# A change to a kernel

A Trainium2 kernel in raw Bass. Each change is traced through the code before it is run; then its result is given, and at the end why.

## The inputs

The reference program's inputs, by name, type and shape:

~~~text
x: float32 [6250, 64]
src: int32 [206250]
dst: int32 [206250]
edge_attr_48: float32 [206250, 48]
edge_type_3: int32 [206250]
L0_gnn_u: float32 [1, 16]
L0_gnn_W1: float32 [112, 256]
L0_gnn_b1: float32 [256]
L0_gnn_W2: float32 [256, 64]
L0_gnn_b2: float32 [64]
L1_gnn_W: float32 [128, 64]
L1_gnn_b: float32 [64]
L2_gnn_W_att: float32 [64, 512]
L2_gnn_att_src: float32 [8, 64]
L2_gnn_att_dst: float32 [8, 64]
L2_gnn_bias_att: float32 [64]
L2_gnn_W1: float32 [64, 128]
L2_gnn_b1: float32 [128]
L2_gnn_W2: float32 [128, 64]
L2_gnn_b2: float32 [64]
L2_gnn_ln1_g: float32 [64]
L2_gnn_ln1_b: float32 [64]
L2_gnn_ln2_g: float32 [64]
L2_gnn_ln2_b: float32 [64]
L3_gnn_W_rel: float32 [3, 64, 64]
L3_gnn_W_self: float32 [64, 64]
L3_gnn_b_self: float32 [64]
~~~

## The kernel

This version passes the check below. Parts that the changes do not touch are left out, as marked.

~~~python
import concourse.bass as bass
from concourse import mybir
from contextlib import ExitStack
f32, i32, bf16 = mybir.dt.float32, mybir.dt.int32, mybir.dt.bfloat16
ALU = mybir.AluOpType
ACT = mybir.ActivationFunctionType
X = mybir.AxisListType.X
P = 128
D = 64
FE = 48
# ... lines 11 to 17 stand in the diff
BIG = 1e30
LN_EPS = 1e-5
def rows_of(n):
    a = n // 16 * 16
    return [(0, a), (a, n)] if a < n else [(0, n)]
class Chain:
    def __init__(self, nc, ctx, name, loops=0):
        self.sem = {k: ctx.enter_context(nc.semaphore(f"{name}_{k}")) for k in ("c", "hw", "sw")}
        self.pace = ctx.enter_context(nc.semaphore(f"{name}_pace"))
        self.loops, self.steps, self.prev = loops, [], None
    def end(self):
        kind = self.steps[-1][2]
        total = sum(1 if k == "c" else 16 * n for _, _, k, n in self.steps if k == kind)
        return self.sem[kind], total * self.loops + 1 if self.loops else total
    def add(self, engine, fn, kind="c", n=1):
        self.steps.append((engine, fn, kind, n))
    def run(self, engine, eng):
        total = {"c": 0, "hw": 0, "sw": 0}
        for _, _, kind, n in self.steps:
            total[kind] += 1 if kind == "c" else 16 * n
        if not any(s[0] == engine for s in self.steps):
            return
        if self.steps[0][0] == engine and self.prev:
            eng.wait_ge(*self.prev.end())
        if self.loops:
            assert self.steps[-1][2] == "c"
            if self.steps[0][0] == engine:
                eng.sem_inc(self.sem["c"], 1)
# ... lines 46 to 51 left out
    def _body(self, engine, eng, i, total, credit):
        count = {"c": credit, "hw": 0, "sw": 0}
        before = "c"
        for e, fn, kind, n in self.steps:
            if e == engine and (count[before] or credit):
                eng.wait_ge(self.sem[before], i * total[before] + count[before])
                if self.loops and engine == "tensor":
                    eng.sem_inc(self.pace, 1)
            if e == engine:
                done = fn(eng, i)
                for d in done if isinstance(done, list) else [done]:
                    d.then_inc(self.sem[kind], 1 if kind == "c" else 16)
            count[kind] += 1 if kind == "c" else 16 * n
            before = kind
def build(nc, x, src, dst, edge_attr, edge_type, w0a, b0a, w0b, b0b, w1, b1, watt, att_s, att_d, batt, wf1, bf1, wf2,
          bf2, g1, be1, g2, be2, w3, b3, out):
    N, E = x.shape[0], src.shape[0]
    T = -(-E // (P * 2 * HALF)) * 2 * HALF
    EP = P * T
    J = -(-(N + 1) // (P * JB)) * JB
    NP = P * J
    HI = NP // P
# ... lines 74 to 83 left out
    h1_d = dram("h1_table", [NP, D])
    as_d = dram("att_src_table", [NP, HEADS])
    hw_d = dram("att_feature_table", [NP, HD])
    y3_d = dram("relation_table", [3 * NP, D])
    run_d = dram("running_sums", [EP, D])
# ... lines 89 to 95 left out
    def per_edge(t):
        return t[0:EP, :].rearrange("(p t) f -> p t f", t=T)
    top = ExitStack()
    with top:
        def sb(name, shape, dt=f32, ctx=top):
            return ctx.enter_context(nc.sbuf_tensor(name, shape, dt))
        def sem(name):
            return top.enter_context(nc.semaphore(name))
        ps = [top.enter_context(nc.psum_tensor(f"bank{b}", [P, 512], f32)) for b in range(8)]
# ... lines 105 to 108 left out
        src_i = sb("src_i", [P, T], i32)
        same = sb("same_dst", [P, T])
        ident = sb("ident", [P, P])
# ... lines 112 to 118 left out
        run = [sb(f"run{h}", [P, HALF, D]) for h in range(2)]
        idx = [sb(f"idx{h}", [P, HALF], i32) for h in range(2)]
        mask = [sb(f"mask{h}", [P, HALF]) for h in range(2)]
        def bc(ap, shape):
            return ap.to_broadcast(shape)
        def normalise(ch, dst_t, src_t, tmp, relu=True, gain=None, shift=None):
# ... lines 125 to 128 left out
            ch.add(V, lambda e, i: e.tensor_scalar(st[:, :], st[:, :], 1.0 / D, None, ALU.mult))
            ch.add(V, lambda e, i: e.tensor_tensor(dst_t[:, :, :], src_t[:, :, :], bc(s3, full), ALU.subtract))
            ch.add(V, lambda e, i: e.tensor_tensor(tmp[:, :, :], dst_t[:, :, :], dst_t[:, :, :], ALU.mult))
            ch.add(V, lambda e, i: e.tensor_reduce(st2[:, :], tmp[:, :, :], X, ALU.add))
            ch.add(V, lambda e, i: e.tensor_scalar(st2[:, :], st2[:, :], 1.0 / D, LN_EPS, ALU.mult, ALU.add))
            ch.add("scalar", lambda e, i: e.activation(st2[:, :], st2[:, :], ACT.Sqrt))
            ch.add(V, lambda e, i: e.reciprocal(st2[:, :], st2[:, :]))
            ch.add(V, lambda e, i: e.tensor_tensor(dst_t[:, :, :], dst_t[:, :, :], bc(q3, full), ALU.mult))
            if relu:
                ch.add(V, lambda e, i: e.tensor_scalar(dst_t[:, :, :], dst_t[:, :, :], 0.0, None, ALU.max))
            if gain is not None:
                ch.add(V, lambda e, i: e.tensor_tensor(dst_t[:, :, :], dst_t[:, :, :],
                                                       bc(gain[:, :].unsqueeze(1), full), ALU.mult))
                ch.add(V, lambda e, i: e.tensor_tensor(dst_t[:, :, :], dst_t[:, :, :],
                                                       bc(shift[:, :].unsqueeze(1), full), ALU.add))
        def stage(*chains):
            for a, b in zip(chains, chains[1:]):
                b.prev = a
            with nc.Block() as block:
                for name in ("sync", "gpsimd", "scalar", "vector", "tensor"):
                    def body(e, name=name):
                        for ch in chains:
                            ch.run(name, e)
                    getter = {"sync": block.sync, "gpsimd": block.gpsimd, "scalar": block.scalar,
                              "vector": block.vector, "tensor": block.tensor}[name]
                    getter(body)
# ... lines 155 to 162 stand in the diff
        iota = sb("iota_row", [P, P], f32, l0)
        lower = sb("strict_lower", [P, P], f32, l0)
        upper = sb("strict_upper", [P, P], f32, l0)
        dumprow = sb("dump_row", [P, 1], f32, l0)
        ones = sb("ones", [P, 1], f32, l0)
        zero = sb("zero", [P, 1024], f32, l0)
        c0 = ExitStack()
        dst_i = sb("dst_i", [P, T], i32, c0)
        dtmp = sb("dst_tmp", [P, T], i32, c0)
        edge_d = sb("edge_of_runs", [P, 3], i32, c0)
# ... lines 173 to 175 left out
        def load_runs(e, tile, flat):
            body = flat[0:(P - 1) * T].rearrange("(p t) -> p t", t=T)
            d = [e.dma_start(tile[a:b, :], body[a:b, :]) for a, b in rows_of(P - 1)]
            return d + [e.dma_start(tile[P - 1:P, 0:TAILE], flat[(P - 1) * T:E].unsqueeze(0))]
        def node_rows(e, tile, flat, back=False):
            body = flat[0:PN * J, :].rearrange("(p j) f -> p j f", j=J)
            pairs = [(tile[a:b, :, :], body[a:b, :, :]) for a, b in rows_of(PN)]
            pairs.append((tile[PN:PN + 1, 0:TAILN, :], flat[PN * J:N, :].unsqueeze(0)))
            return [e.dma_start(b, a) if back else e.dma_start(a, b) for a, b in pairs]
        ch = chain("setup")
        def clear(e, i):
            e.memset(xs[:, :, :], 0.0)
            e.memset(src_i[:, :], 0)
            e.memset(dst_i[:, :], N)
            e.memset(src0[:, :], N)
# ... lines 191 to 229 left out
        def constants(e, i):
            e.iota(iota[:, :], [[1, P]], base=0, channel_multiplier=0, allow_small_or_imprecise_dtypes=True)
            e.iota(dumprow[:, :], [[0, 1]], base=DUMP, channel_multiplier=1, allow_small_or_imprecise_dtypes=True)
            e.iota(link[:, :, :], [[1, J], [J, P]], base=0, channel_multiplier=0, allow_small_or_imprecise_dtypes=True)
            e.affine_select(out=ident[:, :], in_=ident[:, :], compare_op=ALU.not_equal, fill=1.0, base=0,
                            pattern=[[-1, P]], channel_multiplier=1)
            e.affine_select(out=lower[:, :], in_=lower[:, :], compare_op=ALU.is_gt, fill=0.0, base=0,
# ... lines 237 to 241 left out
        def same_a(e, i):
            e.tensor_tensor(same[:, 1:T], dst_i[:, 1:T], dst_i[:, 0:T - 1], ALU.is_equal)
            e.tensor_tensor(same[:, 0:1], dst_i[:, 0:1], prev_d[:, :], ALU.is_equal)
            e.tensor_copy(edge_f[:, :], edge_d[:, :])
            e.tensor_copy(first_i[:, :], dst_i[:, 0:1])
            e.tensor_copy(last_f[:, :], dst_i[:, T - 1:T])
            e.tensor_copy(src0f[:, :], src0[:, :])
# ... lines 249 to 253 left out
        ch.add(V, lambda e, i: e.tensor_tensor(prevf[:, :], edge_f[:, 1:2], edge_f[:, 2:3], ALU.is_equal))
        ch.add(V, lambda e, i: e.scalar_tensor_tensor(linkf[:, :], edge_f[:, 1:2], 1.0, prevf[:, :], ALU.add,
                                                      ALU.mult))
        ch.add(V, lambda e, i: e.tensor_scalar(linkf[:, :], linkf[:, :], -1.0, None, ALU.add))
# ... lines 258 to 274 stand in the diff
                                         "hist_added", "dup", "targets", "val_free", "pace"))
            s_add = [sem(f"l0_acc{k}") for k in range(NACC)]
            s_init, s_tail = sem("l0_init"), sem("l0_tail")
            LOOPS = T // (2 * HALF)
            attr_v = edge_attr[0:P * TF, :].rearrange("(p t) f -> p t f", t=TF)
            with nc.Block() as block:
                @block.sync
# ... lines 282 to 288 stand in the diff
                            e.wait_ge(s_tail, 16)
                            e.dma_start(attr[h][0:REST, HALF - 1, :], edge_attr[P * TF:E, :]).then_inc(s_tail, 16)
                            e.wait_ge(s_tail, 32)
                            e.dma_start(attr[h][:, 0:HALF - 1, :], attr_v[:, t0:TF, :]).then_inc(s_attr[h], 16)
                        else:
                            e.dma_start(attr[h][:, :, :], attr_v[:, bass.ds(t0, HALF), :]).then_inc(s_attr[h], 16)
                    if LOOPS > 1:
                        with e.Fori(0, LOOPS - 1) as i:
                            load(i, 0)
                            load(i, 1)
                    load(LOOPS - 1, 0)
# ... lines 300 to 342 stand in the diff
                        e.memset(val[h][:, :, :], 0.0)
                        last = e.memset(attr[h][:, :, :], 0.0)
# ... lines 345 to 402 stand in the diff
                    e.sem_inc(s_vfree, 1)
                    e.sem_inc(s_tgt, 2)
                    for k in range(NACC):
                        e.dma_start(acc_d[k][0:1, :], zero[0:1, 0:D]).then_inc(s_add[k], 16)
                    with e.Fori(0, LOOPS) as i:
# ... lines 408 to 414 stand in the diff
                                e.sem_inc(s_acc, 1)
                                e.indirect_dma_start(acc_d[k], bass.IndirectOffsetOnAxis(ap=idx[h][:, r:r + 1], axis=0),
                                                     val[h][:, r, :], None, compute_op=ALU.add).then_inc(s_add[k], 16)
                                if r == NACC - 1:
                                    e.sem_inc(s_vfree, 1)
                    for k in range(NACC):
                        e.wait_ge(s_add[k], 16 * (LOOPS * (2 * HALF // NACC) + 1))
        with ExitStack() as ctx:
            cum = sb("cum", [P, P], f32, ctx)
            before = sb("before", [P, 1], f32, ctx)
# ... lines 425 to 429 left out
            both = sb("both", [P, J, D + FE], f32, ctx)
            bothj = sb("both_step", [P, JB, D + FE], f32, ctx)
            ct = sb("both_t", [D + FE, JB * P], f32, ctx)
            ht = sb("hidden_t", [P, 2, JB * P], f32, ctx)
            w0a_s = sb("w0a", [D + FE, 256], f32, ctx)
# ... lines 435 to 492 left out
            lp.add("scalar", untranspose(ct, D + FE))
            def up0(e, i):
                for c in range(2):
                    for b, (lo, hi) in enumerate(((0, 512), (512, JB * P))):
                        last = e.matmul(ps[2 + 2 * c + b][:, 0:hi - lo], w0a_s[:, c * P:(c + 1) * P], ct[:, lo:hi],
# ... lines 498 to 500 left out
            def relu0(e, i):
                for c in range(2):
                    for b, (lo, hi) in enumerate(((0, 512), (512, JB * P))):
                        last = e.activation(ht[:, c, lo:hi], ps[2 + 2 * c + b][:, 0:hi - lo], ACT.Relu,
# ... lines 505 to 507 left out
            def down0(e, i):
                for j in range(JB):
                    for c in range(2):
                        last = e.matmul(ps[6][:, j * D:(j + 1) * D], ht[:, c, j * P:(j + 1) * P], w0b_s[:, c, :],
# ... lines 512 to 514 left out
            def tiles(bank, n=JB, w=D):
                return ps[bank][:, 0:n * w].rearrange("p (j f) -> p j f", f=w)
            lp.add(V, lambda e, i: e.tensor_tensor(xs[:, bass.ds(i * JB, JB), :], xs[:, bass.ds(i * JB, JB), :],
                                                   tiles(6), ALU.add))
            ch2 = chain("norm1")
            normalise(ch2, hs, xs, part)
# ... lines 521 to 594 stand in the diff
                        e.dma_start(per_edge(run_d)[:, h:h + 1, :], hs[:, 0:1, :]).then_inc(s_st[h], 16)
                    for h in range(2):
                        e.wait_ge(s_st[h], 16)
                    with e.Fori(0, LP) as i:
# ... lines 599 to 605 stand in the diff
        def collect(ch, res, table, tail, w):
            ch.add("gpsimd", lambda e, i: [
                e.indirect_dma_start(res[:, j, :], None, table,
                                     bass.IndirectOffsetOnAxis(ap=last_i[:, j:j + 1], axis=0)) for j in range(J)],
                   "sw", J)
            ch.add("vector", lambda e, i: e.tensor_tensor(res[:, :, :], res[:, :, :],
                                                          bc(nonempty[:, :].unsqueeze(2), [P, J, w]), ALU.mult))
            per = 512 // w
            def carry(e, i):
                for j in range(J):
                    last = e.matmul(ps[j // per][:, (j % per) * w:(j % per + 1) * w], link[:, j, :], tail,
                                    start=True, stop=True)
                return last
            ch.add("tensor", carry)
            def fold(e, i):
                for b in range(-(-J // per)):
                    n = min(per, J - b * per)
                    last = e.tensor_tensor(res[:, b * per:b * per + n, :], res[:, b * per:b * per + n, :],
                                           ps[b][:, 0:n * w].rearrange("p (j f) -> p j f", f=w), ALU.add)
                return last
# ... lines 626 to 632 stand in the diff
            neigh = sb("neigh", [P, J, D], f32, ctx)
            pair = sb("pair", [P, JB, 2 * D], f32, ctx)
            pt = sb("pair_t", [P, JB * P], f32, ctx)
            w1_s = sb("w1", [P, D], f32, ctx)
# ... lines 637 to 641 left out
            collect(ch, neigh, run_d, run[1][:, HALF - 1, :], D)
            ch.add(V, lambda e, i: e.tensor_tensor(neigh[:, :, :], neigh[:, :, :],
                                                   bc(rdeg[:, :].unsqueeze(2), [P, J, D]), ALU.mult))
            lp = chain("dense1", J // JB)
            def join(e, i):
                e.tensor_copy(pair[:, :, 0:D], hs[:, bass.ds(i * JB, JB), :])
                return e.tensor_copy(pair[:, :, D:2 * D], neigh[:, bass.ds(i * JB, JB), :])
# ... lines 649 to 651 left out
            def dense1(e, i):
                for j in range(JB):
                    last = e.matmul(ps[2][:, j * D:(j + 1) * D], pt[:, j * P:(j + 1) * P], w1_s[:, :],
# ... lines 655 to 657 left out
            lp.add(V, lambda e, i: e.tensor_tensor(tmp7[:, :, :], tiles(2), bc(b1_s[:, :].unsqueeze(1), [P, JB, D]),
# ... lines 659 to 708 left out
        alpha = sb("alpha", [P, T, HEADS], f32, att)
        selfw = sb("self_weight", [P, J, HEADS], f32, att)
        with ExitStack() as ctx:
            rows8 = [sb(f"logit_rows{h}", [P, HALF, HEADS], f32, ctx) for h in range(2)]
            s_g = [sem(f"l2a_rows{h}") for h in range(2)]
            s_idx, s_use, s_pace = sem("l2a_staged"), sem("l2a_used"), sem("l2a_pace")
            LP = T // (2 * HALF)
            with nc.Block() as block:
                @block.scalar
                def _(e):
                    with e.Fori(0, LP) as i:
                        for h in range(2):
                            hh = i * 2 + h
                            e.wait_ge(s_use, hh + 1)
                            e.copy(idx[h][:, :], src_i[:, bass.ds(hh * HALF, HALF)]).then_inc(s_idx, 1)
                @block.gpsimd
                def _(e):
                    with e.Fori(0, LP) as i:
                        for h in range(2):
                            hh = i * 2 + h
                            e.wait_ge(s_idx, hh + 1)
                            e.sem_inc(s_pace, 1)
                            for r in range(HALF):
                                e.indirect_dma_start(rows8[h][:, r, :], None, as_d,
                                                     bass.IndirectOffsetOnAxis(ap=idx[h][:, r:r + 1], axis=0))\
                                 .then_inc(s_g[h], 16)
                @block.vector
                def _(e):
                    e.sem_inc(s_use, 2)
                    with e.Fori(0, LP) as i:
                        for h in range(2):
                            e.wait_ge(s_g[h], (i + 1) * 16 * HALF)
                            e.tensor_copy(alpha[:, bass.ds((i * 2 + h) * HALF, HALF), :], rows8[h][:, :, :])\
                             .then_inc(s_use, 1)
        with ExitStack() as ctx:
# ... lines 744 to 824 left out
            for k in range(NCH):
                o, b = rc[k % 2], rc[(k + 1) % 2]
                sx.add("sync", lambda e, i, k=k: e.dma_start(tab[:, :, :], per_edge(spread_d)[:, chunk(k), :]), "hw")
                sx.add(V, scans(same[:, chunk(k)], lambda a: tab[:, :, a], lambda a: tab[:, :, a],
                                lambda a: tabl[:, a:a + 1], ALU.mult, ALU.add, 2 * HEADS))
                sx.add(V, lambda e, i: e.tensor_copy(tabl[:, :], tab[:, TC - 1, :]))
                al = alpha[:, chunk(k), :]
                sx.add(V, lambda e, i, al=al: e.tensor_tensor(al, al, tab[:, :, 0:HEADS], ALU.add))
                sx.add(V, leaky(al, al))
                sx.add(V, lambda e, i, al=al: e.tensor_tensor(al, al, tab[:, :, HEADS:16], ALU.subtract))
                sx.add("scalar", lambda e, i, al=al: e.activation(al, al, ACT.Exp))
                init = (lambda a, b=b: b[:, TC - 1, a:a + 1]) if k else (lambda a: 0.0)
                sx.add(V, scans(same[:, chunk(k)], lambda a, k=k: alpha[:, chunk(k), a], lambda a, o=o: o[:, :, a],
                                init, ALU.mult, ALU.add))
                sx.add("sync", lambda e, i, k=k, o=o: e.dma_start(per_edge(run8_d)[:, chunk(k), :], o[:, :, :]), "hw")
            collect(sx, mx, run8_d, rc[(NCH - 1) % 2][:, TC - 1, :], HEADS)
# ... lines 841 to 843 left out
            sx.add(V, lambda e, i: e.tensor_scalar(am[:, :, 0:HEADS], mx[:, :, :], 1.0 / HEADS, None, ALU.mult))
            sx.add(V, lambda e, i: e.tensor_tensor(selfw[:, :, :], selfw[:, :, :], am[:, :, 0:HEADS], ALU.mult))
# ... lines 846 to 848 left out
            for k in range(NCH):
                sx.add("sync", lambda e, i, k=k: e.dma_start(tab[:, :, :], per_edge(spread_d)[:, chunk(k), :]), "hw")
                sx.add(V, scans(same[:, chunk(k)], lambda a: tab[:, :, a], lambda a: tab[:, :, a],
                                lambda a: tabl[:, a:a + 1], ALU.mult, ALU.add))
                sx.add(V, lambda e, i: e.tensor_copy(tabl[:, 0:HEADS], tab[:, TC - 1, 0:HEADS]))
                al = alpha[:, chunk(k), :]
# ... lines 855 to 862 stand in the diff
            vecs = {n: sb(f"row_{n}", [P, D], f32, ctx) for n in ("batt", "g1", "be1", "g2", "be2", "bf2")}
            wf1_s = sb("wf1", [D, 2 * D], f32, ctx)
            bf1_s = sb("bf1", [P, 1], f32, ctx)
            wf2_s = sb("wf2", [2 * D, D], f32, ctx)
            feat = sb("self_features", [P, JB, HD], f32, ctx)
# ... lines 868 to 870 left out
            t7 = sb("x1_step_t", [D, JB * P], f32, ctx)
            hid = sb("hidden2_t", [P, JB * P], f32, ctx)
            ch = chain("nodes2")
            rowsrc = {"batt": batt, "g1": g1, "be1": be1, "g2": g2, "be2": be2, "bf2": bf2}
# ... lines 875 to 881 stand in the diff
            lp.add(V, lambda e, i: e.tensor_tensor(
                feat[:, :, :].rearrange("p j (a f) -> p (j a) f", f=D),
                feat[:, :, :].rearrange("p j (a f) -> p (j a) f", f=D),
                bc(sw7[:, :, :].rearrange("p j a -> p (j a)").unsqueeze(2), [P, JB * HEADS, D]), ALU.mult))
            lp.add(V, lambda e, i: e.tensor_reduce(self7[:, :, :],
                                                   feat[:, :, :].rearrange("p j (a f) -> p j f a", f=D), X, ALU.add))
            lp.add(V, lambda e, i: e.tensor_tensor(res[:, bass.ds(i * JB, JB), :], res[:, bass.ds(i * JB, JB), :],
# ... lines 889 to 891 left out
            ch2.add(V, lambda e, i: e.tensor_tensor(res[:, :, :], res[:, :, :], hs[:, :, :], ALU.add))
            ch2.add(V, lambda e, i: e.tensor_tensor(res[:, :, :], res[:, :, :],
                                                    bc(vecs["batt"][:, :].unsqueeze(1), full), ALU.add))
            normalise(ch2, x1, res, hs, relu=False, gain=vecs["g1"], shift=vecs["be1"])
            lp2 = chain("ffn", J // JB)
            lp2.add(V, lambda e, i: e.tensor_copy(step7[:, :, :], x1[:, bass.ds(i * JB, JB), :]))
            lp2.add("tensor", transposes(step7, D))
            lp2.add("scalar", untranspose(t7, D))
            def up2(e, i):
                e.matmul(ps[2][:, :], wf1_s[:, :], t7[:, 0:512], start=True, stop=True)
                return e.matmul(ps[3][:, 0:JB * P - 512], wf1_s[:, :], t7[:, 512:JB * P], start=True, stop=True)
            lp2.add("tensor", up2)
            def relu2(e, i):
                e.activation(hid[:, 0:512], ps[2][:, :], ACT.Relu, bias=bf1_s[:, 0:1])
                return e.activation(hid[:, 512:JB * P], ps[3][:, 0:JB * P - 512], ACT.Relu, bias=bf1_s[:, 0:1])
# ... lines 907 to 924 left out
        idx3 = sb("relation_index", [P, T], i32)
        with ExitStack() as ctx:
# ... lines 927 to 941 left out
            lp.add(V, lambda e, i: e.tensor_copy(step7[:, :, :], hs[:, bass.ds(i * JB, JB), :]))
            lp.add("tensor", transposes(step7, D))
            lp.add("scalar", untranspose(t7, D))
            def relate(e, i):
                for j in range(JB):
                    last = e.matmul(ps[2 + j // 2][:, (j % 2) * 256:(j % 2 + 1) * 256], t7[:, j * P:(j + 1) * P],
# ... lines 948 to 950 left out
            def evac3(e, i):
                for j in range(JB):
                    o = ps[2 + j // 2][:, (j % 2) * 256:(j % 2) * 256 + 192].rearrange("p (r f) -> p r f", f=D)
                    last = e.copy(rel[:, :, j, :], o)
                return last
            lp.add("scalar", evac3)
            lp.add("sync", lambda e, i: [
                e.dma_start(per_node(y3_d[r * NP:(r + 1) * NP, :])[:, bass.ds(i * JB, JB), :], rel[:, r, :, :])
                for r in range(3)], "hw", 3)
            def keep(e, i):
                for b in range(4):
                    n = min(2, JB - 2 * b)
                    v = ps[2 + b][:, 0:n * 256].rearrange("p (j f) -> p j f", f=256)[:, :, 192:256]
                    last = e.tensor_tensor(own[:, bass.ds(i * JB + 2 * b, n), :], v,
                                           bc(b3_s[:, :].unsqueeze(1), [P, n, D]), ALU.add)
                return last
            lp.add(V, keep)
# ... lines 968 to 974 stand in the diff
            collect(ch, res, run_d, run[1][:, HALF - 1, :], D)
            ch.add(V, lambda e, i: e.tensor_tensor(res[:, :, :], res[:, :, :], own[:, :, :], ALU.add))
            ch.add(V, lambda e, i: e.scalar_tensor_tensor(res[:, :, :], res[:, :, :], 0.0, xs[:, :, :], ALU.max,
                                                          ALU.add))
            ch.add("sync", lambda e, i: node_rows(e, res, out, back=True), "hw", len(rows_of(PN)) + 1)
            stage(ch)
def kernel(**inputs):
# ... lines 982 to 987 left out
    given = {
        "x": g["x"], "src": g["src"], "dst": g["dst"], "edge_attr": g["edge_attr_48"], "edge_type": g["edge_type_3"],
        "w0a": g["L0_gnn_W1"], "b0a": g["L0_gnn_b1"].reshape(2, 128).T, "w0b": g["L0_gnn_W2"], "b0b": g["L0_gnn_b2"],
# ... lines 991 to 995 left out
        "w3": _np.concatenate([w_rel[0].T, w_rel[1].T, w_rel[2].T, g["L3_gnn_W_self"].T], axis=1),
# ... lines 997 to 1007 left out
~~~

## The check

Each version is built for the chip and then run in the instruction-level simulator with its race detector on. The run must end, and the outputs must be finite and agree with the reference within bounds. A version can fail by a data race, a semaphore race, a deadlock, NaN or inf, wrong values, a read of memory that it has not written, or a refusal by the build. The simulator fills memory that was never written with NaN and refuses most reads of bytes that still belong to an earlier tile. The race detector takes semaphore waits and drains, with what follows from them, as order. Queue order serves between TensorE's matmuls and transposes, except in the row-tile case below; on another engine it does not order a compute instruction's write after an earlier compute instruction's read, whatever the distance. It also counts as data races, when nothing orders them, two engines on one PSUM bank and 32-partition quadrant, reads included; two matmuls from different row tiles of one tiling mode into one bank and quadrant; and two Pool instructions in which different Q7 cores both read or both write the same 16 partitions, the cores being counted from each operand's start partition. A wait on an engine's compute instruction covers its earlier compute instructions. Most reads of SBUF or PSUM bytes last written under another tensor's name are refused, padding included.

## Change 1, to the kernel above

~~~diff
--- before.py
+++ after.py
@@ -11,7 +11,6 @@
 HEADS = 8
 HD = HEADS * D
 HALF = 26
-BHALF = 13
 NACC = 4
 JB = 7
 NCH = 4
@@ -155,8 +154,8 @@
         def chain(name, loops=0):
             return Chain(nc, top, name, loops)
         l0 = ExitStack()
-        src0 = sb("src0", [P, T], i32, l0)
-        src0f = sb("src0f", [P, T], f32, l0)
+        src0 = sb("src0", [P, T + HALF], i32, l0)
+        src0f = sb("src0f", [P, T + HALF], f32, l0)
         dlo = sb("dst_lo", [P, T], f32, l0)
         dhi = sb("dst_hi", [P, T], f32, l0)
         hist = sb("hist", [P, P], f32, l0)
@@ -258,17 +257,19 @@
         ch.add(V, lambda e, i: e.tensor_scalar(link[:, :, :], link[:, :, :], linkf[:, 0:1], None, ALU.is_equal))
         stage(ch)
         c0.close()
+        GROUPS = [(r, min(r + 4, HALF)) for r in range(0, HALF, 4)]
+        NG = len(GROUPS)
+        assert NG % 2
         with ExitStack() as ctx:
             attr = [sb(f"attr{h}", [P, HALF, FE], f32, ctx) for h in range(2)]
             val = [sb(f"val{h}", [P, HALF, D], f32, ctx) for h in range(2)]
-            eq = [sb(f"eq{k}", [P, P], f32, ctx) for k in range(4)]
+            eq = [sb(f"eq{k}", [P, 4, P], f32, ctx) for k in range(2)]
             sfs = [sb(f"src_tile{h}", [P, HALF], f32, ctx) for h in range(2)]
             dups = [sb(f"dups{h}", [P, HALF], f32, ctx) for h in range(2)]
-            scr = [sb(f"scratch{k}", [P, P], f32, ctx) for k in range(4)]
+            scr = [sb(f"scratch{k}", [P, P], f32, ctx) for k in range(8)]
             tgt = sb("target_f", [P, HALF], f32, ctx)
             ohlo = [sb(f"onehot_lo{h}", [P, HALF, P], bf16, ctx) for h in range(2)]
             ohhi = [sb(f"onehot_hi{h}", [P, HALF, HI], bf16, ctx) for h in range(2)]
-            HB = HALF // 2
             s_attr = [sem(f"l0_attr{h}") for h in range(2)]
             s_stage, s_psrc, s_eq, s_sum, s_val, s_hot, s_hist, s_hadd, s_dup, s_tgt, s_vfree, s_acc = (
                 sem(f"l0_{n}") for n in ("staged", "src_rows", "equal", "summed", "values", "onehots", "hist",
@@ -282,7 +283,7 @@
                 def _(e):
                     e.wait_ge(s_init, 1)
                     def load(i, h, last=False):
-                        e.wait_ge(s_sum, (i * 2 + h + 1) * HB + 1)
+                        e.wait_ge(s_sum, (i * 2 + h + 1) * NG + 1)
                         t0 = (i * 2 + h) * HALF
                         if last:
                             e.dma_start(attr[h][:, HALF - 1, :], zero[:, 0:FE]).then_inc(s_tail, 16)
@@ -300,43 +301,42 @@
                     load(LOOPS - 1, 1, last=True)
                 @block.tensor
                 def _(e):
-                    e.sem_inc(s_sum, 2 * HB + 1)
+                    e.sem_inc(s_sum, 2 * NG + 1)
                     e.wait_ge(s_init, 1)
                     with e.Fori(0, LOOPS) as i:
                         for h in range(2):
                             hh = i * 2 + h
                             e.wait_ge(s_stage, hh + 1)
-                            def rows(b):
-                                B = hh * HB + b
-                                e.wait_ge(s_eq, B + 1)
-                                for u in range(2):
-                                    last = e.transpose(ps[(h + b) % 2][:, u * P:(u + 1) * P],
-                                                       bc(sfs[h][:, 2 * b + u:2 * b + u + 1], [P, P]), ident[:, :])
+                            def rows(k):
+                                lo, hi = GROUPS[k]
+                                e.wait_ge(s_eq, hh * NG + k + 1)
+                                for r in range(lo, hi):
+                                    last = e.transpose(ps[(h + k) % 2][:, (r - lo) * P:(r - lo + 1) * P],
+                                                       bc(sfs[h][:, r:r + 1], [P, P]), ident[:, :])
                                 last.then_inc(s_psrc, 1)
-                            def sums(b):
-                                B = hh * HB + b
-                                e.wait_ge(s_eq, B + 3)
-                                e.wait_ge(s_val, B + 1)
-                                if b == 0:
+                            def sums(k):
+                                lo, hi = GROUPS[k]
+                                e.wait_ge(s_eq, hh * NG + k + 3)
+                                e.wait_ge(s_val, hh * NG + k + 1)
+                                if k == 0:
                                     e.wait_ge(s_attr[h], (i + 1) * 16)
-                                for u in range(2):
-                                    o = ps[2 + (h + b) % 2][:, u * D:(u + 1) * D]
-                                    e.matmul(o[:, 0:FE], eq[2 * ((h + b) % 2) + u][:, :], attr[h][:, 2 * b + u, :],
-                                             start=True, stop=True)
-                                    last = e.matmul(o[:, FE:FE + 1], eq[2 * ((h + b) % 2) + u][:, :], ones[:, :],
-                                                    start=True, stop=True)
+                                for r in range(lo, hi):
+                                    o = ps[2 + (h + k) % 2][:, (r - lo) * D:(r - lo + 1) * D]
+                                    same_src = eq[(h + k) % 2][:, r - lo, :]
+                                    e.matmul(o[:, 0:FE], same_src, attr[h][:, r, :], start=True, stop=True)
+                                    last = e.matmul(o[:, FE:FE + 1], same_src, ones[:, :], start=True, stop=True)
                                 last.then_inc(s_sum, 1)
                             rows(0)
+                            for k in range(1, NG):
+                                rows(k)
+                                sums(k - 1)
+                            sums(NG - 1)
                             e.wait_ge(s_hot, hh + 1)
                             e.wait_ge(s_hadd, hh + 1)
                             for r in range(HALF):
                                 last = e.matmul(ps[4][0:HI, 0:P], ohhi[h][:, r, :], ohlo[h][:, r, :],
                                                 start=(r == 0), stop=(r == HALF - 1))
                             last.then_inc(s_hist, 1)
-                            for b in range(1, HB):
-                                rows(b)
-                                sums(b - 1)
-                            sums(HB - 1)
                 @block.vector
                 def _(e):
                     for h in range(2):
@@ -345,58 +345,61 @@
                     last.then_inc(s_init, 1)
                     e.sem_inc(s_eq, 2)
                     e.sem_inc(s_hadd, 1)
+                    e.sem_inc(s_hist, 1)
                     with e.Fori(0, LOOPS) as i:
                         for h in range(2):
                             hh = i * 2 + h
                             t0 = hh * HALF
+                            e.wait_ge(s_stage, hh + 1)
+                            for k, (lo, hi) in enumerate(GROUPS):
+                                G, n, m = hh * NG + k, hi - lo, (h + k) % 2
+                                e.wait_ge(s_psrc, G + 1)
+                                e.wait_ge(s_sum, G + 2 * NG)
+                                e.wait_ge(s_eq, G + 1)
+                                for r in range(lo, hi):
+                                    e.scalar_tensor_tensor(scr[4 * m + r - lo][:, :], ps[m][:, (r - lo) * P:(r - lo + 1) * P],
+                                                           sfs[h][:, r:r + 1], lower[:, :], ALU.is_equal, ALU.mult,
+                                                           accum_out=dups[h][:, r:r + 1])
+                                e.tensor_tensor(eq[m][:, 0:n, :], ps[m][:, 0:n * P].rearrange("p (r j) -> p r j", j=P),
+                                                bc(sfs[h][:, lo:hi].unsqueeze(2), [P, n, P]), ALU.is_equal)\
+                                 .then_inc(s_eq, 1)
+                            e.wait_ge(s_eq, (hh + 1) * NG + 2)
+                            e.tensor_scalar(dups[h][:, :], dups[h][:, :], 0.0, None, ALU.is_equal).then_inc(s_dup, 1)
+                            e.wait_ge(s_dup, hh * 3 + 1)
+                            e.scalar_tensor_tensor(tgt[:, :], sfs[h][:, :], dumprow[:, 0:1], dups[h][:, :],
+                                                   ALU.subtract, ALU.mult).then_inc(s_dup, 1)
+                            e.wait_ge(s_dup, hh * 3 + 2)
+                            e.tensor_scalar(tgt[:, :], tgt[:, :], dumprow[:, 0:1], None, ALU.add).then_inc(s_dup, 1)
+                            e.wait_ge(s_dup, hh * 3 + 3)
+                            e.wait_ge(s_vfree, hh + 1)
+                            e.tensor_copy(idx[h][:, :], tgt[:, :]).then_inc(s_tgt, 1)
                             e.tensor_tensor(ohlo[h][:, :, :], bc(iota[:, :].unsqueeze(1), [P, HALF, P]),
                                             bc(dlo[:, bass.ds(t0, HALF)].unsqueeze(2), [P, HALF, P]), ALU.is_equal)
                             e.tensor_tensor(ohhi[h][:, :, :], bc(iota[:, 0:HI].unsqueeze(1), [P, HALF, HI]),
                                             bc(dhi[:, bass.ds(t0, HALF)].unsqueeze(2), [P, HALF, HI]),
                                             ALU.is_equal).then_inc(s_hot, 1)
-                            e.wait_ge(s_stage, hh + 1)
-                            for b in range(HB):
-                                B = hh * HB + b
-                                e.wait_ge(s_psrc, B + 1)
-                                e.wait_ge(s_sum, B + 1 + 2 * HB + 1 - 2)
-                                e.wait_ge(s_eq, B + 1)
-                                for u in range(2):
-                                    r = 2 * b + u
-                                    row = ps[(h + b) % 2][:, u * P:(u + 1) * P]
-                                    k = 2 * ((h + b) % 2) + u
-                                    e.scalar_tensor_tensor(scr[k][:, :], row, sfs[h][:, r:r + 1], lower[:, :],
-                                                           ALU.is_equal, ALU.mult, accum_out=dups[h][:, r:r + 1])
-                                    last = e.tensor_scalar(eq[k][:, :], row, sfs[h][:, r:r + 1], None,
-                                                           ALU.is_equal)
-                                last.then_inc(s_eq, 1)
-                            e.wait_ge(s_eq, (hh + 1) * HB + 2)
-                            e.tensor_scalar(dups[h][:, :], dups[h][:, :], 0.0, None, ALU.is_equal).then_inc(s_dup, 1)
-                            e.wait_ge(s_dup, hh * 3 + 1)
-                            e.scalar_tensor_tensor(tgt[:, :], sfs[h][:, :], dumprow[:, 0:1], dups[h][:, :],
-                                                   ALU.subtract, ALU.mult).then_inc(s_dup, 1)
-                            e.wait_ge(s_dup, hh * 3 + 2)
-                            e.tensor_scalar(tgt[:, :], tgt[:, :], dumprow[:, 0:1], None,
-                                            ALU.add).then_inc(s_dup, 1)
-                            e.wait_ge(s_dup, hh * 3 + 3)
-                            e.wait_ge(s_vfree, hh + 1)
-                            e.tensor_copy(idx[h][:, :], tgt[:, :]).then_inc(s_tgt, 1)
                             e.wait_ge(s_hist, hh + 1)
                             e.tensor_tensor(hist[0:HI, :], hist[0:HI, :], ps[4][0:HI, 0:P], ALU.add)\
                              .then_inc(s_hadd, 1)
+                    e.wait_ge(s_hist, 2 * LOOPS + 1)
+                    e.wait_ge(s_hadd, 2 * LOOPS + 1)
+                    e.tensor_tensor(hist[0:HI, :], hist[0:HI, :], ps[4][0:HI, 0:P], ALU.add)
                 @block.scalar
                 def _(e):
                     e.wait_ge(s_init, 1)
                     e.sem_inc(s_val, 2)
+                    e.copy(sfs[0][:, :], src0f[:, 0:HALF]).then_inc(s_stage, 1)
                     with e.Fori(0, LOOPS) as i:
                         for h in range(2):
                             hh = i * 2 + h
-                            e.wait_ge(s_tgt, hh + 1)
-                            e.copy(sfs[h][:, :], src0f[:, bass.ds(hh * HALF, HALF)]).then_inc(s_stage, 1)
+                            e.wait_ge(s_tgt, hh + 2)
+                            e.copy(sfs[1 - h][:, :], src0f[:, bass.ds((hh + 1) * HALF, HALF)]).then_inc(s_stage, 1)
                             e.wait_ge(s_vfree, hh + 1)
-                            for b in range(HB):
-                                e.wait_ge(s_sum, hh * HB + b + 1 + 2 * HB + 1)
-                                e.copy(val[h][:, 2 * b:2 * b + 2, 0:FE + 1],
-                                       ps[2 + (h + b) % 2][:, 0:2 * D].rearrange("p (u f) -> p u f", f=D)[:, :, 0:FE + 1])\
+                            for k, (lo, hi) in enumerate(GROUPS):
+                                n = hi - lo
+                                e.wait_ge(s_sum, hh * NG + k + 1 + 2 * NG + 1)
+                                e.copy(val[h][:, lo:hi, 0:FE + 1],
+                                       ps[2 + (h + k) % 2][:, 0:n * D].rearrange("p (u f) -> p u f", f=D)[:, :, 0:FE + 1])\
                                  .then_inc(s_val, 1)
                 @block.gpsimd
                 def _(e):
@@ -408,7 +411,7 @@
                         for h in range(2):
                             hh = i * 2 + h
                             e.wait_ge(s_tgt, hh + 3)
-                            e.wait_ge(s_val, (hh + 1) * HB + 2)
+                            e.wait_ge(s_val, (hh + 1) * NG + 2)
                             for r in range(HALF):
                                 q, k = divmod(h * HALF + r, NACC)
                                 e.wait_ge(s_add[k], (i * (2 * HALF // NACC) + q) * 16 + 16)
@@ -521,74 +524,103 @@
             ch2.add("sync", lambda e, i: e.dma_start(per_node(h1_d), hs[:, :, :]), "hw")
             stage(ch, lp, ch2)
         l0.close()
-        def edge_pass(name, table, index, gbuf, C, alpha=None):
-            LP = T // (2 * C)
-            s_g = [sem(f"{name}_rows{h}") for h in range(2)]
+        def edge_pass(name, table, index, gbuf, alpha=None):
+            LP = T // (2 * HALF)
+            wide = alpha is not None
+            s_rows = [sem(f"{name}_rows{k}") for k in range(NG if wide else 2)]
             s_st = [sem(f"{name}_store{h}") for h in range(2)]
-            s_idx, s_use, s_step, s_run, s_mul, s_mix = (
-                sem(f"{name}_{n}") for n in ("staged", "used", "step", "run", "scaled", "mixed"))
-            wide = alpha is not None
-            groups = [(0, 8), (8, C)] if wide else []
+            s_idx, s_pace, s_step, s_run, s_mul, s_mix, s_free = (
+                sem(f"{name}_{n}") for n in ("staged", "pace", "step", "run", "scaled", "mixed", "free"))
             with ExitStack() as ctx, nc.Block() as block:
-                astage = [sb(f"{name}_alpha{h}", [P, C, HEADS], f32, ctx) for h in range(2)] if wide else None
+                if wide:
+                    astage = [sb(f"{name}_alpha{h}", [P, HALF, HEADS], f32, ctx) for h in range(2)]
+                    mixed = sb(f"{name}_mixed", [P, 4, D], f32, ctx)
                 @block.scalar
                 def _(e):
                     with e.Fori(0, LP) as i:
                         for h in range(2):
                             hh = i * 2 + h
                             e.wait_ge(s_run, hh + 1)
-                            e.copy(idx[h][:, 0:C], index[:, bass.ds(hh * C, C)])
+                            e.copy(idx[h][:, :], index[:, bass.ds(hh * HALF, HALF)])
                             if wide:
-                                e.copy(astage[h][:, :, :], alpha[:, bass.ds(hh * C, C), :])
-                            e.copy(mask[h][:, 0:C], same[:, bass.ds(hh * C, C)]).then_inc(s_idx, 1)
+                                e.copy(astage[h][:, :, :], alpha[:, bass.ds(hh * HALF, HALF), :])
+                            e.copy(mask[h][:, :], same[:, bass.ds(hh * HALF, HALF)]).then_inc(s_idx, 1)
                 @block.gpsimd
                 def _(e):
                     with e.Fori(0, LP) as i:
                         for h in range(2):
                             hh = i * 2 + h
                             e.wait_ge(s_idx, hh + 1)
-                            e.sem_inc(s_use, 1)
-                            for r in range(C):
-                                e.indirect_dma_start(gbuf[h][:, r, :], None, table,
-                                                     bass.IndirectOffsetOnAxis(ap=idx[h][:, r:r + 1], axis=0))\
-                                 .then_inc(s_g[h], 16)
+                            e.sem_inc(s_pace, 1)
+                            for k, (lo, hi) in enumerate(GROUPS):
+                                if wide:
+                                    e.wait_ge(s_free, hh * NG + k + 1)
+                                    e.sem_inc(s_pace, 1)
+                                for r in range(lo, hi):
+                                    to = gbuf[0 if wide else h][:, r, :]
+                                    e.indirect_dma_start(to, None, table,
+                                                         bass.IndirectOffsetOnAxis(ap=idx[h][:, r:r + 1], axis=0))\
+                                     .then_inc(s_rows[k if wide else h], 16)
                 @block.vector
                 def _(e):
                     e.sem_inc(s_run, 2)
-                    e.memset(run[1][:, C - 1, :], 0.0).then_inc(s_step, 1)
+                    if wide:
+                        e.sem_inc(s_free, NG)
+                    e.memset(run[1][:, HALF - 1, :], 0.0).then_inc(s_step, 1)
                     with e.Fori(0, LP) as i:
                         for h in range(2):
                             hh = i * 2 + h
-                            e.wait_ge(s_g[h], (i + 1) * 16 * C)
+                            def step(r, row):
+                                before_row = run[h][:, r - 1, :] if r else run[1 - h][:, HALF - 1, :]
+                                e.wait_ge(s_step, hh * HALF + r + 1)
+                                e.scalar_tensor_tensor(run[h][:, r, :], before_row, mask[h][:, r:r + 1], row,
+                                                       ALU.mult, ALU.add).then_inc(s_step, 1)
+                            def scale(k):
+                                lo, hi = GROUPS[k]
+                                e.wait_ge(s_rows[k], (hh + 1) * 16 * (hi - lo))
+                                g3 = gbuf[0][:, lo:hi, :].rearrange("p r (a f) -> p (r a) f", f=D)
+                                a3 = astage[h][:, lo:hi, :].rearrange("p r a -> p (r a)").unsqueeze(2)
+                                e.tensor_tensor(g3, g3, bc(a3, [P, (hi - lo) * HEADS, D]), ALU.mult)\
+                                 .then_inc(s_mul, 1)
+                            def steps(k):
+                                lo, hi = GROUPS[k]
+                                G = hh * NG + k
+                                e.wait_ge(s_mix, G + 1)
+                                e.wait_ge(s_step, hh * HALF + lo + 1)
+                                g4 = gbuf[0][:, lo:hi, (HEADS - 1) * D:HD]
+                                o = ps[(h * NG + k) % 2][:, 0:(hi - lo) * D].rearrange("p (r f) -> p r f", f=D)
+                                e.tensor_tensor(mixed[:, 0:hi - lo, :], o, g4, ALU.add).then_inc(s_free, 1)
+                                e.wait_ge(s_free, G + NG + 1)
+                                for r in range(lo, hi):
+                                    step(r, mixed[:, r - lo, :])
                             e.wait_ge(s_idx, hh + 1)
+                            e.wait_ge(s_st[h], i * 16 + 16)
                             if wide:
-                                g4 = gbuf[h][:, :, :].rearrange("p r (a f) -> p (r a) f", f=D)
-                                a4 = astage[h][:, :, :].rearrange("p r a -> p (r a)").unsqueeze(2)
-                                e.tensor_tensor(g4, g4, bc(a4, [P, C * HEADS, D]), ALU.mult).then_inc(s_mul, 1)
-                                e.wait_ge(s_mix, hh + 1)
-                            e.wait_ge(s_st[h], i * 16 + 16)
-                            for r in range(C):
-                                before_row = run[h][:, r - 1, :] if r else run[1 - h][:, C - 1, :]
-                                row = ps[2 * h + r // 8][:, (r % 8) * D:(r % 8 + 1) * D] if wide else gbuf[h][:, r, :]
-                                e.wait_ge(s_step, hh * C + r + 1)
-                                last = e.scalar_tensor_tensor(run[h][:, r, :], before_row, mask[h][:, r:r + 1], row,
-                                                              ALU.mult, ALU.add).then_inc(s_step, 1)
-                            e.wait_ge(s_step, (hh + 1) * C + 1)
+                                scale(0)
+                                for k in range(1, NG):
+                                    scale(k)
+                                    steps(k - 1)
+                                steps(NG - 1)
+                            else:
+                                e.wait_ge(s_rows[h], (i + 1) * 16 * HALF)
+                                for r in range(HALF):
+                                    step(r, gbuf[h][:, r, :])
+                            e.wait_ge(s_step, (hh + 1) * HALF + 1)
                             e.sem_inc(s_run, 1)
                 if wide:
                     @block.tensor
                     def _(e):
                         with e.Fori(0, LP) as i:
                             for h in range(2):
-                                hh = i * 2 + h
-                                e.wait_ge(s_mul, hh + 1)
-                                e.wait_ge(s_run, hh + 1)
-                                g4 = gbuf[h][:, :, :].rearrange("p r (a f) -> p r a f", f=D)
-                                for n, (lo, hi) in enumerate(groups):
-                                    for a in range(HEADS):
-                                        last = e.matmul(ps[2 * h + n][:, 0:(hi - lo) * D], ident[:, :],
-                                                        g4[:, lo:hi, a, :], start=(a == 0), stop=(a == HEADS - 1))
-                                last.then_inc(s_mix, 1)
+                                for k, (lo, hi) in enumerate(GROUPS):
+                                    G = (i * 2 + h) * NG + k
+                                    e.wait_ge(s_mul, G + 1)
+                                    e.wait_ge(s_free, G + NG - 1)
+                                    g4 = gbuf[0][:, lo:hi, :].rearrange("p r (a f) -> p r a f", f=D)
+                                    for a in range(HEADS - 1):
+                                        last = e.matmul(ps[(h * NG + k) % 2][:, 0:(hi - lo) * D], ident[:, :],
+                                                        g4[:, :, a, :], start=(a == 0), stop=(a == HEADS - 2))
+                                    last.then_inc(s_mix, 1)
                 @block.sync
                 def _(e):
                     for h in range(2):
@@ -599,7 +631,7 @@
                         for h in range(2):
                             hh = i * 2 + h
                             e.wait_ge(s_run, hh + 3)
-                            e.dma_start(per_edge(run_d)[:, bass.ds(hh * C, C), :], run[h][:, 0:C, :])\
+                            e.dma_start(per_edge(run_d)[:, bass.ds(hh * HALF, HALF), :], run[h][:, :, :])\
                              .then_inc(s_st[h], 16)
                     for h in range(2):
                         e.wait_ge(s_st[h], 16 * (LP + 1))
@@ -626,7 +658,7 @@
             ch.add("vector", fold)
         with ExitStack() as ctx:
             g = [sb(f"rows_l1_{h}", [P, HALF, D], f32, ctx) for h in range(2)]
-            edge_pass("l1", h1_d, src_i, g, HALF)
+            edge_pass("l1", h1_d, src_i, g)
         asn = sb("att_src_node", [P, J, HEADS])
         adn = sb("att_dst_node", [P, J, HEADS])
         with ExitStack() as ctx:
@@ -855,8 +887,8 @@
                 sx.add(V, lambda e, i, al=al: e.tensor_tensor(al, al, tab[:, :, 0:HEADS], ALU.mult))
             stage(sx)
         with ExitStack() as ctx:
-            g = [sb(f"rows_l2_{h}", [P, BHALF, HD], f32, ctx) for h in range(2)]
-            edge_pass("l2", hw_d, src_i, g, BHALF, alpha)
+            g = [sb("rows_l2", [P, HALF, HD], f32, ctx)]
+            edge_pass("l2", hw_d, src_i, g, alpha)
         with ExitStack() as ctx:
             res = sb("att_out", [P, J, D], f32, ctx)
             x1 = sb("x1", [P, J, D], f32, ctx)
@@ -875,7 +907,7 @@
             ch.add("sync", lambda e, i: [e.dma_start(vecs[n][:, :], rowsrc[n].partition_broadcast(P)) for n in vecs] +
                    [e.dma_start(wf1_s[:, :], wf1), e.dma_start(bf1_s[:, :], bf1), e.dma_start(wf2_s[:, :], wf2)],
                    "hw", 9)
-            collect(ch, res, run_d, run[1][:, BHALF - 1, :], D)
+            collect(ch, res, run_d, run[1][:, HALF - 1, :], D)
             lp = chain("self_edges", J // JB)
             lp.add(V, lambda e, i: e.tensor_copy(sw7[:, :, :], selfw[:, bass.ds(i * JB, JB), :]))
             lp.add("sync", lambda e, i: e.dma_start(feat[:, :, :], per_node(hw_d)[:, bass.ds(i * JB, JB), :]), "hw")
@@ -968,7 +1000,7 @@
             stage(ch, lp)
         with ExitStack() as ctx:
             g = [sb(f"rows_l3_{h}", [P, HALF, D], f32, ctx) for h in range(2)]
-            edge_pass("l3", y3_d, idx3, g, HALF)
+            edge_pass("l3", y3_d, idx3, g)
         with ExitStack() as ctx:
             res = sb("rel_sum", [P, J, D], f32, ctx)
             ch = chain("nodes3")
~~~

### Trace

1. Hunks in order.
 - BHALF goes.
 - `src0`, `src0f` widen to T + 26.
 - GROUPS and NG are added; `eq` becomes two [P, 4, P], `scr` eight tiles, HB goes.
 - The sync load wait uses NG.
 - The l0 tensor body handles four rows per bank (banks 0-3), and the histogram matmuls (bank 4) move after the sums.
 - The l0 vector body gets `s_hist` pre-incremented, grouped eq, one-hots later, and a histogram add one half behind plus a last one after the loop.
 - The scalar engine stages `sfs` one half ahead.
 - The Pool wait uses NG.
 - `edge_pass` is rewritten: one wide gather buffer, `s_rows[k]`, `s_free`, `mixed`, banks 0 and 1.
 - Callers lose C and BHALF.

2. Group shapes. `range(0, 26, 4)` gives (0,4) to (20,24) and (24,26), so NG = 7 and is odd. G = 7*hh + k has the parity of h + k, so banks alternate across the half boundary. Four transposes of 128 fp32 columns fill exactly one 2 KiB bank, and sums use at most 4 * 64 = 256 columns. The shapes fit.

3. Are banks 0 and 1 reused too early? `rows(k)` waits `s_eq` for G + 1. The credit is 2, so group G-2 gives 2 + (G-1) = G+1. G=0 and G=1 pass on credit, G=7 needs group 5. The increment sits on the `tensor_tensor` after the group's `scalar_tensor_tensor` reads and covers them. Closed.

4. Is `eq[m]` overwritten under the sums? Vector waits `s_sum` for G + 14; the credit is 15, and sums of G-2 bring it to 15 + G - 1 = G + 14. `scr` and `eq` reuse on vector is covered by `s_eq` at G + 1. Both vector forms take one PSUM tensor and one SBUF tensor, which is legal. `sums(k)` waits `s_eq` for G + 3, which is group G itself, and `s_val` for G + 1, which is the copy of G-2. The scalar copy waits `s_sum` for G + 16, exactly sums G. `attr` loads at hh wait 7(hh+1)+1, which is half hh-2 finished. All hold.

5. Is the early staging of `sfs` safe? The first copy brings `s_stage` to 1. In half hh scalar waits `s_tgt` for hh + 2; with Pool's credit of 2 that is the target copy of half hh-1, the last vector reader of `sfs[1-h]`, and the transposes reading it preceded that. At hh=0 the credit serves and `sfs[1]` is unused. The last trip reads columns T to T+25 of `src0f`; `e.memset(src0[:, :], N)` and `e.tensor_copy(src0f[:, :], src0[:, :])` cover them. The loads of `src0` are left out, so whether their slices match the new width is not shown. The printed part holds.

6. Targets. `s_eq` at 7(hh+1)+2 covers all groups of the half, accumulator outputs included; `s_dup` steps 3hh+1, +2, +3 order the chain. `idx[h]` is guarded by `s_vfree` as before. One-hots for hh rewrite `ohlo[h]` last read by the histogram of hh-2. The add of half hh-1 waited `s_hist` for hh, which with credit 1 counts histograms 0 to hh-2. Closed.

7. Histogram counts. Credits are `e.sem_inc(s_hadd, 1)` and `e.sem_inc(s_hist, 1)`. In half hh vector waits `s_hist` for hh + 1: credit plus histograms 0 to hh-1. So it adds histogram hh-1, one half behind, and raises `s_hadd` to hh + 2. After the loop it waits for 2*LOOPS + 1 and adds the last one.

8. Question: is histogram hh held until the add of hh-1 has read bank 4? Tensor waits `e.wait_ge(s_hot, hh + 1)` and `e.wait_ge(s_hadd, hh + 1)`. At hh=1 it needs `s_hadd` >= 2, which the add in half 0 provides. The add that reads histogram 0 is in half 1 and raises `s_hadd` to 3. Tensor does not wait for 3.

9. Does another wait close it? `s_hot` at hh + 1 is raised by the `ohhi` write, which vector issues immediately before the add, so it covers nothing of that add. `s_eq`, `s_val` and `s_attr` for half hh come from earlier work. Once `ohhi` completes, vector may read `ps[4][0:HI, 0:P]` while tensor starts `e.matmul(ps[4][0:HI, 0:P], ..., start=(r == 0), ...)`. Neither waits for the other. At hh=0 it is the same: vector passes on the `s_hist` credit and reads bank 4, tensor passes on the `s_hadd` credit and writes it. The Trainium skill's PSUM page says a TensorE write and a VectorE read of one bank and quadrant at once are a collision, which hardware does not arbitrate. In the earlier order the same count matched, because the add of hh came only after histogram hh.

10. First add: at hh=0 it reads bank 4 before any histogram. No printed line writes bank 4 earlier; the setup lines are left out, so whether it was zeroed there is unknown. If never written, that read is itself a fault at the same place.

11. `hist` read after write on vector: later `s_eq` and `s_dup` waits in the next half cover the earlier add, and the final add waits `s_hadd` at 2*LOOPS + 1. Closed.

12. Wide edge pass. Credit of `s_free` is 7. Pool waits G + 1, which is group G-7 freed, the previous user of those rows. Tensor waits G + 6, which is group G-2 freed, for its bank. `steps` waits `s_mix` G + 1, then `s_step` at 26*hh + lo + 1, so the old `mixed` rows have been consumed; then `s_free` G + 8 orders the new `mixed` before the steps. Per-k gather counts are (hh+1)*16*n, four rows or two in the last group, and no later half's gather is in flight before the free. Tensor mixes heads 0 to 6, vector adds head 7. All eight are covered. `idx[h]` and `astage[h]` are guarded by `s_run`.

13. Space. The l0 scope grows 2 KiB for `eq`, 2 KiB for `scr`, and 208 bytes; in l2 the gather buffer stays 53,248 bytes while `astage` grows 832 and `mixed` adds 1,024. The total cannot be formed from the printed lines.

14. Weighing. The edge pass, grouping and staging counts close. The bank 4 read and the next histogram's write are unordered in every half, since the `s_hadd` threshold is one short for an add that now trails. The unwritten first read is possible but rests on unseen setup. The forecast is a data race, a PSUM bank conflict on bank 4, first in half 0.

Verdict before the run: it fails with a data race (chance of passing: 6 in 100).

### Result

The version read memory that it had not written, or went out of bounds.

~~~text
RuntimeError: Attempt to read data for psum tensor bank4 (id: 5) accessed memory that's uninitialized
~~~

## Trying a fix

Step 10 names the `bank4` read: half 0's add passes on the `s_hist` credit. Bank 4 needs zeros first. Steps 8 and 9 need `s_hadd` at `hh + 2`. Early staging also leaves vector's first `s_tgt` increment unordered with scalar's wait for Pool's credit; swapping Pool's credits orders it.

~~~diff
--- before.py
+++ after.py
@@ -333,5 +333,5 @@
                             sums(NG - 1)
                             e.wait_ge(s_hot, hh + 1)
-                            e.wait_ge(s_hadd, hh + 1)
+                            e.wait_ge(s_hadd, hh + 2)
                             for r in range(HALF):
                                 last = e.matmul(ps[4][0:HI, 0:P], ohhi[h][:, r, :], ohlo[h][:, r, :],
@@ -340,4 +340,5 @@
                 @block.vector
                 def _(e):
+                    e.memset(ps[4][0:HI, 0:P], 0.0)
                     for h in range(2):
                         e.memset(val[h][:, :, :], 0.0)
@@ -404,6 +405,6 @@
                 @block.gpsimd
                 def _(e):
+                    e.sem_inc(s_tgt, 2)
                     e.sem_inc(s_vfree, 1)
-                    e.sem_inc(s_tgt, 2)
                     for k in range(NACC):
                         e.dma_start(acc_d[k][0:1, :], zero[0:1, 0:D]).then_inc(s_add[k], 16)
~~~

The first add reads zeros, ordered by `s_init` and `s_stage`. Histogram hh waits for the add of half hh, which needs only histogram hh-1, so no cycle forms; the total 2 * LOOPS + 1 stands. Vector's `s_vfree` wait now follows the `s_tgt` credit. No space is added. The main risk is a later fault in `edge_pass` that the early stop hid, though its printed counts close. Chance of passing: 83 in 100.

The patched version passed the check.

The patched version passed; it was not run on a chip. The memset cures the reported read, and `hh + 2` orders the race of steps 8 and 9, which no run reported. The swap is needless, as vector's increment was not "unordered with scalar's wait": group 4 waits for `s_sum` at 18, hence sums 2, hence `s_val` at 3, which scalar raises after that wait. No hunk was tested alone.

## Why change 1 failed

The check refuses a read of unwritten memory. In the passing kernel the wait on `s_hist` had no credit, so the first add needed histogram 0 itself.

The second rule is the check's count of two engines on one PSUM bank and quadrant as a race. The old code was safe with the same `s_hadd` count, since each add followed its own histogram.

A chip could give wrong values too. The Trainium skill's PSUM page says data persists across kernels, so the first add could put stale values into `hist`; the first kernel in a fresh process reads 0.0.

The trace in hindsight. Step 10 reached the place, then step 14 set it aside: "The unwritten first read is possible but rests on unseen setup." The ranking gave weight to an earlier initializing write although no printed line made one. Step 7 already gave the arithmetic that the credit alone passes the first wait. A newly enabled first read with no printed writer should have ranked first.

The race of steps 8 and 9 is real by the counts, though the run of change 1 did not name it: at hh = 1 tensor needs 2, and the credit plus the add of half 0 already give 2. In the patched version tensor needs 3 there, which the add of half 1 supplies. The thresholds G + 14 and G + 16 of step 4 and G + 6 of step 12 hold. Step 5 is wrong to call the target copy the last vector reader of `sfs[1-h]`: that copy reads only `tgt`. The last reader is the earlier `scalar_tensor_tensor` that writes `tgt`, and the wait on the copy covers it.

To carry over. When a consumer is moved one trip behind its producer with a semaphore credit, check what its first trip reads and who wrote it, then recount the reverse semaphore, whose old credit may let the producer run ahead of the trailing read.
